# A change to a kernel

A Trainium2 kernel in raw Bass. Each change is traced through the code before it is run; then its result is given, and at the end why.

## The inputs

From the reference program:

~~~python
kernel_name = 'mk_early_fusion_d1_tok_img1024_r4_94a5b7'
~~~

The reference program's inputs, by name, type and shape:

~~~text
x: float32 [64, 3, 96, 96]
txt: float32 [64, 77, 256]
L0_tok_W: float32 [256, 768]
L0_tok_b: float32 [256]
L0_tok_cls_token: float32 [1, 1, 256]
L0_tok_pos_enc: float32 [1, 37, 256]
L0_attn_Wq: float32 [256, 256]
L0_attn_bq: float32 [256]
L0_attn_Wk: float32 [256, 256]
L0_attn_bk: float32 [256]
L0_attn_Wv: float32 [256, 256]
L0_attn_bv: float32 [256]
L0_attn_Wo: float32 [256, 256]
L0_attn_bo: float32 [256]
L0_ffn_gate_w: float32 [8, 256]
L0_ffn_w_gate: float32 [8, 128, 256]
L0_ffn_w_up: float32 [8, 128, 256]
L0_ffn_w_down: float32 [8, 256, 128]
~~~

## The kernel

This version passes the check below. Parts that the changes do not touch are left out, as marked.

~~~python
from contextlib import ExitStack
import numpy as np
import concourse.bass as bass
from concourse import mybir
F32 = mybir.dt.float32
F32R = mybir.dt.float32r
BF16 = mybir.dt.bfloat16
I32 = mybir.dt.int32
U32 = mybir.dt.uint32
ALU = mybir.AluOpType
ACT = mybir.ActivationFunctionType
AX_X = mybir.AxisListType.X
P = 128
IMAGES = 64
PAIRS = IMAGES // 2
PATCHES = 36
CLS_AT = PATCHES
TXT = 77
TOK = PATCHES + 1 + TXT
TOKENS = IMAGES * TOK
D = 256
KC = D // P
# ... lines 23 to 25 left out
DH = D // HEADS
HPC = P // DH
KVW = P + HPC
EXPERTS = 8
INNER = 128
# ... lines 31 to 37 stand in the diff
POS_N, POS_LOW = PATCHES + 3, 64
POS_K = POS_LOW + 48
TILES = (TOKENS + EXPERTS * (P - 1)) // P
NO_TOKEN = 1 << 20
EARLY_PAIRS = 23
# ... lines 43 to 48 left out
CONSTS = {
    "c_ident": (P, P), "c_earlier": (TOK, TOK), "c_mask": (P, KVW), "c_weight8": (TOK, EXPERTS),
# ... lines 51 to 56 left out
KGW = D + EXPERTS
RANK_AT, EARLY_AT = KC * KVW, 320
# ... lines 59 to 62 left out
DROP_W = KGW + D + D
X_RING = 3
class Turn:
# ... lines 66 to 78 left out
    def slot(self, ring):
        return self.c % ring
    def rounds(self, ring, back=0):
        return self.m * (self.unroll // ring) + (self.c - back) // ring + 1
def build(nc, x, txt, w_tok, pos, wq, bq, wkgv, wo, wo_rows, bias, drop, bias_kv, bo_col, wgu_in, wdown_in, ids, consts, slots, out):
    scratch = nc.dram_tensor("sorted_rows", (EXPERTS * REGION + P, ROW), F32, kind="Internal").ap()
    with ExitStack() as ctx:
        def sb(name, shape, dt=F32, at=ctx):
            return at.enter_context(nc.sbuf_tensor(name, shape, dt))
        def parts(name, shape, at=ctx):
# ... lines 89 to 94 left out
        wq_hi, wq_lo = parts("wq", [P, KC, D])
        wkgv_hi, wkgv_lo = parts("wkgv", [P, KC, KGW + D])
        wo_hi, wo_lo = parts("wo", [P, KC, KGW])
        wgu = sb("wgu", [P, EXPERTS, KC, 2 * INNER])
        bq_s = sb("bq_s", [P, KC])
# ... lines 100 to 102 left out
        bias_bf = sb("bias_bf", [P, KGW], BF16)
# ... lines 104 to 112 left out
        con, at = {}, 0
# ... lines 114 to 122 left out
        stats1 = sb("stats1", [TOK, 2, 6])
# ... lines 124 to 129 left out
        xnT_hi, xnT_lo = parts("xnT", [P, 2, KC, QW])
# ... lines 131 to 144 left out
        with ExitStack() as room:
# ... lines 146 to 148 left out
            pos_r = sb("pos_r", [POS_K, SEL_W + D], F32R, room)
            w_tok_hi, w_tok_lo = parts("w_tok", [P, FC, D], room)
            bias_s = sb("bias_s", [BIAS_R, KGW], at=room)
            drop_s = sb("drop_s", [P, DROP_W], at=room)
            bias_kv_s = sb("bias_kv_s", [1, 2 * D], at=room)
# ... lines 154 to 162 stand in the diff
            v_sb = sb("v_sb", [TOK, 2, KC, KVW], at=room)
            kv_sb = sb("kv_sb", [P, 2, KC, KVW], at=room)
            den = sb("den", [TOK, 2, HEADS], at=room)
            z = sb("z", [TOK, 2, HEADS], at=room)
            attn = sb("attn", [TOK, 2, D], at=room)
# ... lines 168 to 179 left out
            first = sb("first", [TOK, 2], at=room)
# ... lines 181 to 193 left out
        sizes = [4 * X_UNIT, FC * D, KC * (KGW + D), KC * D, KC * KGW, KC * D]
# ... lines 195 to 201 left out
        b_att = ps("b_att", [P, 2, 512])
        b_w = ps("b_w", [P, 2, 512])
        b_t = ps("b_t", [P, 512])
        b_x, b_gu = (b_v[:, :], b_t[:, :]), (b_kg[:, 0, :], b_kg[:, 1, :])
        def turn_a_bank(m):
            return (b_w, b_att)[m.slot(2)][:, 0, 0:DUO * P]
        def down_bank(m):
            return (b_w, b_att)[m.slot(2)][:, 1, 0:DUO * D]
        gate_mean, wo_gates, bo_gate = b_v[:, 0:EXPERTS], b_v[:, EXPERTS:3 * EXPERTS], b_v[0:BIAS_R, 3 * EXPERTS:4 * EXPERTS]
        def turn_attn_bank(p):
            return b_t if p < PAIRS - 1 else b_att[:, 0, :]
        def out_banks(p):
            return b_w if p < PAIRS - 1 else b_att
        def rank_bank(p):
            return b_att[0:TOK, int(p == PAIRS - 3), RANK_AT:RANK_AT + 2 * EXPERTS]
        early_held, early_ends = b_att[0:EXPERTS, 0, EARLY_AT:EARLY_AT + 1], b_att[0:1, 0, EARLY_AT:EARLY_AT + ENDS_W]
# ... lines 218 to 223 stand in the diff
        def tiles_of(m):
            return [Turn(0, DUO * m.n + k) for k in range(DUO)]
        s_const = sem("s_const")
        s_tokw = sem("s_tokw")
        s_tokw2 = sem("s_tokw2")
# ... lines 229 to 239 left out
        s_posb = sem("s_posb")
# ... lines 241 to 250 left out
        stats1_done = sem("stats1_done")
        mv1_ready = sem("mv1_ready")
# ... lines 253 to 255 left out
        xnT_hi_ready = sem("xnT_hi_ready")
        xnT_lo_ready = sem("xnT_lo_ready")
        q_done = sem("q_done")
        q_parts = sem("q_parts")
        q_ready = sem("q_ready")
# ... lines 261 to 267 left out
        apply_done = sem("apply_done")
# ... lines 269 to 273 left out
        attnT_lo_ready = sem("attnT_lo_ready")
# ... lines 275 to 287 left out
        logits_ready = sem("logits_ready")
# ... lines 289 to 325 left out
        def straight(steps, step):
            for i in steps:
                step(Turn(0, i))
# ... lines 329 to 335 left out
        def units(eng, unit, order):
            for what in order:
# ... lines 338 to 341 left out
                elif isinstance(what, int):
# ... lines 343 to 345 left out
        def row_pieces(pairs):
            pieces = []
            for image in range(2 * pairs[0], 2 * pairs[-1] + 2):
                first, end = image * PATCHES, (image + 1) * PATCHES
                for t in range(first // P, (end - 1) // P + 1):
                    pieces.append((image, t, max(first, t * P), min(end, (t + 1) * P)))
            return pieces
        def pos_bank(n):
            return (b_w[:, 0, :], b_w[:, 1, :], b_t[:, :], b_v[:, :], b_kg[:, 1, :])[n]
        def patch_bank(t):
            bank = (b_att, b_kg)[(t.c // 2) % 2]
# ... lines 357 to 359 left out
        def _(sp):
# ... lines 361 to 365 left out
            def load_text(n):
                p = Turn(0, n)
                if p.had(2):
                    sp.wait_ge(mv1_ready, p.upto(2))
                sp.dma_start(rows_all[CLS_AT + 1:TOK, 2 * n:2 * n + 2, 0:D],
                             txt[:, 2 * n:2 * n + 2]).then_inc(s_in[p.slot(2)], 16)
            def patch_rows(k):
                for image, t, first, end in row_pieces(ROW_SETS[k]):
                    at = first - image * PATCHES
                    sp.wait_ge(patches_ready, t + 1)
                    sp.dma_start(rows_all[at:at + end - first, image, 0:D],
                                 patch_out[first - t * P:end - t * P, t]).then_inc(patch_in[k], 16)
# ... lines 378 to 380 left out
            def load_down(n):
# ... lines 382 to 384 left out
                half = slice(n * EXPERTS // 2, (n + 1) * EXPERTS // 2)
                sp.dma_start(wdown[:, half], wdown_in.rearrange("p (e d) -> p e d", e=EXPERTS)[:, half]).then_inc(s_down_w, 16)
            def cls_rows(n):
                half = slice(n * IMAGES // 2, (n + 1) * IMAGES // 2)
# ... lines 389 to 402 left out
            sp.dma_start(bq_s[:], bq).then_inc(s_small, 16)
# ... lines 404 to 479 left out
        def _(pool):
            G = nc.gpsimd
            def rstd1_of(p):
                k = p % 8
                pool.wait_ge(s_prep, 1)
                pool.wait_ge(mv1_ready, p + 1)
                if p >= 1:
                    pool.wait_ge(rstd1_step, 5 * p)
                if p >= 8:
                    pool.wait_ge(logits_ready, p - 7)
                G.tensor_scalar(ve1[:, 0, :], mv1[:, p % 2, :, 1], LN_EPS, None, ALU.add).then_inc(rstd1_step, 1)
                G.tensor_scalar(ve1[:, 1, :], mv1[:, p % 2, :, 0], -1.0, None, ALU.mult).then_inc(rstd1_step, 1)
                pool.wait_ge(rstd1_step, 5 * p + 2)
                G.tensor_tensor(rstd1[:, k, :], ve1[:, 0, :], half_neg[0:TOK, :], ALU.pow).then_inc(rstd1_step, 1)
                pool.wait_ge(rstd1_step, 5 * p + 3)
                G.tensor_tensor(shift1[:, k, :], ve1[:, 1, :], rstd1[:, k, :], ALU.mult).then_inc(rstd1_step, 1)
                G.tensor_tensor(spread1[:, k, :], ve1[:, 0, :], rstd1[:, k, :], ALU.mult).then_inc(rstd1_step, 1)
            def rstd2_of(p):
# ... lines 498 to 505 left out
                G.tensor_scalar(ve2[:], mv2[:, k, :, 1], LN_EPS, None, ALU.add).then_inc(rstd2_step, 1)
# ... lines 507 to 519 left out
            def count_chosen(p):
# ... lines 521 to 524 left out
                G.tensor_tensor(so_far[0:TOK, (p + 1) % 2], so_far[0:TOK, p % 2], chosen[:, p % 2],
                                ALU.add).then_inc(so_far_ready, 1)
            def scatter(p):
# ... lines 528 to 530 left out
                G.tensor_scalar(route_w[:], tanh_top[:, p % 2, :], 1.0, 0.5, ALU.add, ALU.mult).then_inc(field_step, 1)
# ... lines 532 to 539 left out
                        out=scratch[0:EXPERTS * REGION, :],
                        out_offset=bass.IndirectOffsetOnAxis(ap=place[:, k, b:b + 1], axis=0),
                        in_=rows[:, k, b, :], in_offset=None).then_inc(scattered[k], 16)
            def step(i):
                if 0 <= i - 3:
# ... lines 545 to 552 stand in the diff
            done = [0]
            def bias_link(ins):
                ins.then_inc(bias_step, 1)
                done[0] += 1
                pool.wait_ge(bias_step, done[0])
            def bias_parts(columns):
                for r, first in enumerate(BIAS_ROWS):
                    below = slice(first, BIAS_R)
                    whole, part = bias_s[below, columns], bias_bf[below, columns]
                    bias_link(G.tensor_copy(part, whole))
                    if r < 2:
                        rest = slice(BIAS_ROWS[r + 1], BIAS_R)
# ... lines 565 to 572 left out
            bias_parts(slice(0, D))
            pool.wait_ge(s_weights, 16 * WEIGHT_DMAS)
            drop_first(wkgv_k[:, :, D:KGW], slice(D, KGW)).then_inc(dropped, 1)
            drop_first(wkgv_k[:, :, 0:D], slice(0, D)).then_inc(dropped, 1)
            drop_first(wkgv_k[:, :, KGW:], slice(KGW, KGW + D)).then_inc(dropped, 1)
            pool.wait_ge(dropped, 2)
            G.tensor_scalar(wkgv_k[0:1, 0, 0:D], bias_kv_s[:, 0:D], 1.0, None, ALU.add).then_inc(dropped, 1)
            pool.wait_ge(dropped, 4)
            G.tensor_copy(wkgv_k[0:1, 0, KGW:], bias_kv_s[:, D:]).then_inc(dropped, 1)
# ... lines 582 to 591 stand in the diff
            count_chosen(PAIRS - 2)
            scatter(PAIRS - 3)
            count_chosen(PAIRS - 1)
            rstd2_of(PAIRS - 2)
            top_value(PAIRS - 2)
# ... lines 597 to 612 left out
        def _(act):
            S = nc.scalar
            def unit(u):
# ... lines 616 to 619 left out
                S.copy(xp_hi[:, u.slot(X_RING)].rearrange("p f n -> p (f n)"), x_in[:, k * X_UNIT:(k + 1) * X_UNIT]).then_inc(x_hi_ready, 1)
            def turned(bank=b_t):
                return bank[:, 0:4 * TOK].rearrange("p (k t) -> p k t", k=KC)
            def attention_high(p):
# ... lines 624 to 626 left out
                S.copy(attnT_hi[:], turned(turn_attn_bank(p))).then_inc(attnT_hi_ready, 1)
            def tanh(p):
# ... lines 629 to 631 left out
                S.activation(tanh_top[:, p % 2, :], top_n[:, p % 2, :], ACT.Tanh, scale=0.5).then_inc(tanh_ready, 1)
            def centred(p):
                act.wait_ge(rstd2_step, 5 * p + 2)
                for b in range(2):
                    last = S.activation(rows[:, p % 4, b, 0:D], rows[:, p % 4, b, 0:D], ACT.Identity,
                                        bias=mean_neg[:, p % 4, b:b + 1])
                last.then_inc(centred_ready, 1)
            def normalised(p):
                act.wait_ge(rstd1_step, 5 * p + 5)
                if p >= 1:
                    act.wait_ge(turn_done, p)
                for b in range(2):
                    last = S.activation(xn[:, b, 1:], rows_all[0:TOK, 2 * p + b, 1:D], ACT.Identity,
                                        bias=shift1[:, p % 8, b:b + 1], scale=rstd1[:, p % 8, b:b + 1])
                last.then_inc(xn_ready, 1)
            def keys(p):
                act.wait_ge(kg_done, p + 1)
                if p >= 4:
                    act.wait_ge(logits_ready, p - 3)
                S.copy(gate_part[:, p % 4], b_kg[0:TOK, :, D:KGW]).then_inc(gate_part_ready, 1)
                if p >= 1:
                    act.wait_ge(k_ready, p)
                S.activation(k_exp[:], b_kg[0:TOK, :, 0:D], ACT.Exp, bias=one_neg[0:TOK, :]).then_inc(kv_parts, 1)
            def values(p):
# ... lines 656 to 658 left out
                S.copy(v_sb[:, :, :, 0:P].rearrange("p b k e -> p (b k) e"),
                       b_v[0:TOK, :].rearrange("p (a e) -> p a e", e=P)).then_inc(v_ready, 1)
            def denominators(p):
                act.wait_ge(apply_done, p + 1)
                if p >= 1:
                    act.wait_ge(z_done, p)
                heads = b_att[0:TOK, :, 0:KC * KVW].rearrange("p b (k w) -> p b k w", k=KC)
                S.activation(den[:].rearrange("p b (k h) -> p b k h", k=KC), heads[:, :, :, P:KVW], ACT.Identity,
# ... lines 667 to 702 stand in the diff
                S.copy(w_tok_hi[:, half].rearrange("p f d -> p (f d)"), w_tok_raw[:, at]).then_inc(w_hi, 1)
            def positions(n):
                act.wait_ge(pos_done, n + 2)
                S.copy(posb[:, 2 * n:2 * n + 2].rearrange("p t d -> p (t d)"), pos_bank(n)).then_inc(posb_ready, 1)
            def positions_last():
                act.wait_ge(pos_done, 1)
                S.copy(posb[:, POS_TILES - 1], pos_bank(4)[:, 0:D]).then_inc(posb_ready, 1)
                S.copy(cls_row[:], pos_bank(4)[0:1, D:2 * D]).then_inc(posb_ready, 1)
            def weight_high(n):
# ... lines 712 to 716 left out
                raw, hi = ((wkgv_raw, wkgv_hi), (wq_raw, wq_hi), (wo_raw, wo_hi))[n]
                S.copy(hi[:].rearrange("p k d -> p (k d)"), raw).then_inc(weight_hi, 1)
            act.wait_ge(bias_step, 1)
            for row in BIAS_ROWS:
                act.dma_start(bias_s[row:row + 1, :], bias).then_inc(s_bias, 16)
# ... lines 722 to 729 left out
            positions(2)
            unit(Turn(0, 3))
            positions(3)
            for n in range(4, PT):
                unit(Turn(0, n))
# ... lines 735 to 740 stand in the diff
            def duo_step(j):
                if (j - 1).within(DUOS):
                    m = j - 1
                    act.wait_ge(turn_a_done, m.upto())
                    if m.had(3):
                        act.wait_ge(down_done, m.upto(3))
                    S.copy(duo(actT, m, 3), turn_a_bank(m).rearrange("p (t n) -> p t n", t=DUO)).then_inc(actT_ready, 1)
                if j.within(DUOS):
                    m = j
                    act.wait_ge(gu_done, m.upto())
                    for t in tiles_of(m):
                        last = S.activation(silu_g[:, t.slot(4)], b_gu[m.slot(2)][:, t.slot(2) * D:t.slot(2) * D + INNER], ACT.Silu,
                                            scale=rows_all[:, t.n, GAIN:GAIN + 1])
                    last.then_inc(silu_ready, 1)
                if (j + 2).within(DUOS):
                    m = j + 2
                    act.wait_ge(turn_x_done, m.upto())
                    S.copy(duo(xsT, m, 3).rearrange("p t k n -> p (t k n)"), b_x[m.slot(2)]).then_inc(xsT_ready, 1)
            attention_high(PAIRS - 2)
            S.activation(silu_ahead[:], bq_s[:, 0:1], ACT.Silu)
# ... lines 761 to 773 left out
        def _(dve):
            V = nc.vector
            def low(to, whole, high):
                return V.tensor_tensor(to, whole, high.bitcast(F32), ALU.subtract)
# ... lines 778 to 783 left out
            V.memset(xn[:, :, 0:1], 1.0)
            V.memset(ones_bf[:], 1.0).then_inc(s_prep, 1)
            def w_tok_part(h):
                half, at = slice(h * FC // 2, (h + 1) * FC // 2), slice(h * FC // 2 * D, (h + 1) * FC // 2 * D)
                dve.wait_ge(w_hi, h + 1)
# ... lines 789 to 798 stand in the diff
                low(pos_r[POS_LOW:, SEL_W:], pos_s[POS_LOW:, SEL_W:], pos_r[POS_LOW:, SEL_W:]).then_inc(pos_split, 1)
            def tables():
                dve.wait_ge(s_const, 16 * CONST_DMAS)
                V.tensor_copy(earlier[:], con["c_earlier"])
                for k in range(2):
                    last = V.tensor_copy(so_far[:, k], con["c_region"].rearrange("p (b e) -> p b e", b=2))
                last.then_inc(s_posb, 1)
            def patches_out(t):
# ... lines 807 to 809 left out
                V.tensor_tensor(patch_out[:, t.n], patch_bank(t), posb[:, t.n % POS_TILES], ALU.add).then_inc(patches_ready, 1)
            def unit(u):
                k = u.slot(4)
                dve.wait_ge(x_hi_ready, u.upto())
                low(xp_lo[:, u.slot(X_RING)].rearrange("p f n -> p (f n)"), x_in[:, k * X_UNIT:(k + 1) * X_UNIT],
# ... lines 815 to 817 left out
            def stats(src, to, mv, done, ready, p):
                for b in range(2):
                    last = V.bn_stats(to[:, b, :], src(b))
                last.then_inc(done, 1)
                dve.wait_ge(done, p + 1)
                for b in range(2):
                    last = V.bn_aggr(mv[:, b, :], to[:, b, :])
                last.then_inc(ready, 1)
            def turned(bank=b_t):
                return bank[:, 0:4 * TOK].rearrange("p (k t) -> p k t", k=KC)
            def stats_1(p):
                for k, pairs in enumerate(ROW_SETS):
                    if p == pairs[0]:
                        dve.wait_ge(patch_in[k], 16 * len(row_pieces(pairs)))
                if p == 0:
                    dve.wait_ge(s_cls_rows, 16)
                if p == PAIRS // 2:
                    dve.wait_ge(s_cls_rows, 32)
                dve.wait_ge(s_in[p % 2], 16 * (p // 2 + 1))
                if p >= 2:
                    dve.wait_ge(rstd1_step, 5 * (p - 1))
# ... lines 839 to 845 stand in the diff
            def masked(p):
                dve.wait_ge(kvm_done, p + 1)
                if p >= 1:
                    dve.wait_ge(apply_done, p)
                V.tensor_tensor(kv_sb[:].rearrange("p b k w -> p (b k) w"),
# ... lines 851 to 861 stand in the diff
                    dve.wait_ge(kvm_done, p)
                V.scalar_tensor_tensor(k_sb[:], k_exp[:], 1.0, b_kg[0:TOK, :, 0:D], ALU.min, ALU.max).then_inc(k_ready, 1)
            def residual(p):
                dve.wait_ge(wo_done, p + 1)
                if p >= 4:
                    dve.wait_ge(scattered[p % 4], 32 * (p // 4))
                V.tensor_tensor(rows[:, p % 4, :, 0:D], out_banks(p)[0:TOK, :, 0:D],
                                rows_all[0:TOK, 2 * p:2 * p + 2, 0:D], ALU.add).then_inc(h2_ready, 1)
            def gate_logits(p):
                dve.wait_ge(wo_done, p + 1)
                dve.wait_ge(gate_part_ready, p + 1)
                for b in range(2):
                    last = V.scalar_tensor_tensor(logits[:, p % 2, b, :], out_banks(p)[0:TOK, b, D:KGW], rstd1[:, p % 8, b:b + 1],
                                                  gate_part[:, p % 4, b, :], ALU.mult, ALU.add)
                last.then_inc(logits_ready, 1)
# ... lines 877 to 881 left out
            def attention(p):
# ... lines 883 to 885 left out
                dve.wait_ge(apply_done, p + 1)
                if p >= 1:
                    dve.wait_ge(turn_attn_done, p)
                heads = b_att[0:TOK, :, 0:KC * KVW].rearrange("p b (k w) -> p b k w", k=KC)
# ... lines 890 to 896 left out
            def route(p):
                dve.wait_ge(logits_ready, p + 1)
# ... lines 899 to 907 left out
                V.tensor_reduce(first[:], ranked[:], AX_X, ALU.max).then_inc(first_ready, 1)
# ... lines 909 to 912 left out
                V.tensor_tensor(chosen[:, p % 2], ranked[:],
                                first[:].rearrange("p (b a) -> p b a", a=1).to_broadcast([TOK, 2, EXPERTS]),
                                ALU.is_equal).then_inc(chosen_ready, 1)
            def places(p):
# ... lines 917 to 923 left out
                for b in range(2):
                    last = V.tensor_tensor_reduce(place_e[:, b, :], rank_bank(p)[:, b * EXPERTS:(b + 1) * EXPERTS],
                                                  chosen[:, p % 2, b, :], 1.0, 0.0, ALU.mult, ALU.add,
# ... lines 927 to 937 left out
            def early_ends_out():
# ... lines 939 to 941 left out
                early_link(V.tensor_scalar(early_f[:, 1:2], early_before, -1.0, float(EARLY_TILES), ALU.mult, ALU.add), 4)
            def over_slots(ap):
                return ap.rearrange("p (a e) -> p a e", a=1).to_broadcast([1, EARLY_TILES, EXPERTS])
            def early_slots():
# ... lines 946 to 948 left out
                V.tensor_reduce(slot_e[:], past[:], AX_X, ALU.add)
                early_link(V.tensor_tensor(past_n[:], past[:], over_slots(ends[:, 0, EXPERTS:2 * EXPERTS]), ALU.mult), 7)
            def early_rows():
                early_link(V.tensor_reduce(slot_s[:], past_n[:], AX_X, ALU.add), 8)
                early_link(V.scalar_tensor_tensor(slot_r[:], slot_s[:], -float(P), slots_s[:, EARLY_TILES * EXPERTS:],
                                                  ALU.mult, ALU.add), 9)
                early_link(V.scalar_tensor_tensor(slot_r2[:], slot_e[:], float(REGION), slot_r[:], ALU.mult, ALU.add), 10)
                V.tensor_copy(slot_row[:, 0:EARLY_TILES], slot_r2[:])
                V.tensor_copy(slot_expert[:, 0:EARLY_TILES], slot_e[:]).then_inc(early_ready, 1)
            def step(i):
                if 0 <= i - 1:
                    masked(i - 1)
                if i == EARLY_PAIRS + 4:
                    early_count()
                if i == EARLY_PAIRS + 5:
                    early_ends_out()
                if 0 <= i - 4:
                    places(i - 4)
                if i == EARLY_PAIRS + 5:
                    early_slots()
                if i == EARLY_PAIRS + 6:
# ... lines 970 to 990 stand in the diff
                dve.wait_ge(gate_pe, 1)
                V.tensor_tensor(gate_c[:], wkgv_k[:, :, D:KGW], gate_mean.rearrange("p (k e) -> p k e", k=1).to_broadcast([P, KC, EXPERTS]),
                                ALU.subtract).then_inc(gate_step, 1)
            def gate_columns():
                dve.wait_ge(gate_pe, 2)
                dve.wait_ge(s_bias, 16 * len(BIAS_ROWS))
                V.tensor_copy(wo_gate, wo_gates.rearrange("p (k e) -> p k e", k=KC)).then_inc(gate_step, 1)
                V.tensor_copy(bias_s[:, D:KGW], bo_gate).then_inc(bo_gate_ready, 1)
            def weight_low(n):
                whole, high, to = ((wkgv_raw, wkgv_hi, wkgv_lo), (wq_raw, wq_hi, wq_lo), (wo_raw, wo_hi, wo_lo))[n]
                dve.wait_ge(weight_hi, n + 1)
                low(to[:].rearrange("p k d -> p (k d)"), whole, high[:].rearrange("p k d -> p (k d)")).then_inc(weight_step, 1)
            def room_setup():
                for n in (PT - 2, PT - 1):
                    patches_out(Turn(0, n))
                dve.wait_ge(patches_ready, PT)
                V.memset(v_sb[:, :, :, P:], 1.0)
# ... lines 1008 to 1015 stand in the diff
                if j.within(DUOS):
                    m = j
                    dve.wait_ge(silu_ready, m.upto())
                    if m.had(2):
                        dve.wait_ge(turn_a_done, m.upto(2))
# ... lines 1021 to 1025 left out
                if (j - 1).within(DUOS):
# ... lines 1027 to 1031 left out
                    for t in tiles_of(m):
                        at = t.slot(2) * D
                        last = V.scalar_tensor_tensor(result[:, t.slot(RESULT_RING)], rows_all[:, t.n, 0:D], rows_all[:, t.n, MEAN:MEAN + 1],
                                                      down_bank(m)[:, at:at + D], ALU.add, ALU.add)
# ... lines 1036 to 1039 left out
            def late_count():
                dve.wait_ge(table_pe, 1)
                V.tensor_copy(tail_at[:], region_ends).then_inc(table_ready, 1)
                table_link(V.tensor_scalar(held_i[:, 0:1], region_end, con["c_regcol"][:, 0:1], float(P - 1), ALU.subtract, ALU.add), 1)
# ... lines 1044 to 1046 left out
            def late_slots():
# ... lines 1048 to 1051 left out
                V.tensor_reduce(slot_e[:], past[:], AX_X, ALU.add)
                table_link(V.tensor_tensor(past_n[:], past[:], over_slots(ends[:, 1, EXPERTS:2 * EXPERTS]), ALU.mult), 7)
            def late_rows():
                table_link(V.tensor_reduce(slot_s[:], past_n[:], AX_X, ALU.add), 8)
                table_link(V.scalar_tensor_tensor(slot_r[:], slot_s[:], -float(P), slots_s[:, EARLY_TILES * EXPERTS:],
                                                  ALU.mult, ALU.add), 9)
                table_link(V.scalar_tensor_tensor(slot_r2[:], slot_e[:], float(REGION), slot_r[:], ALU.mult, ALU.add), 10)
                V.tensor_scalar(slot_row[:, EARLY_TILES:], slot_r2[:], ends[:, 1, 2 * EXPERTS:], float(EXPERTS * REGION),
                                ALU.add, ALU.min)
                V.tensor_scalar(slot_expert[:, EARLY_TILES:], slot_e[:], float(EXPERTS - 1), None, ALU.min).then_inc(table_ready, 1)
# ... lines 1062 to 1068 stand in the diff
            gate_logits(PAIRS - 2)
            places(PAIRS - 3)
            route(PAIRS - 2)
            attention_low(PAIRS - 1)
            stats_2(PAIRS - 2)
# ... lines 1074 to 1086 left out
        def _(pe):
            T = nc.tensor
            def product(to, left, right, start, stop):
                (left_hi, left_lo), (right_hi, right_lo) = left, right
                T.matmul(to, left_hi, right_hi, start=start, stop=False)
                T.matmul(to, left_hi, right_lo, start=False, stop=False)
                return T.matmul(to, left_lo, right_hi, start=False, stop=stop)
            def unit(u):
# ... lines 1095 to 1098 left out
                for f in range(FC):
                    if u.fixed and u.n == 0 and f % (FC // 2) == 0:
                        pe.wait_ge(w_lo, f // (FC // 2) + 1)
                    last = product(patch_bank(u), (xp_hi[:, xk, f, :], xp_lo[:, xk, f, :]),
                                   (w_tok_hi[:, f, :], w_tok_lo[:, f, :]), f == 0, f == FC - 1)
                last.then_inc(unit_done, 1)
            def rank(p):
# ... lines 1106 to 1110 left out
                elif p == PAIRS - 3:
# ... lines 1112 to 1114 left out
                if p == PAIRS - 2:
                    pe.wait_ge(attnT_lo_ready, PAIRS)
                if p == PAIRS - 1:
                    pe.wait_ge(logits_ready, PAIRS)
                ranks = rank_bank(p)
                T.matmul(ranks, earlier[:], chosen[:, p % 2].rearrange("p b e -> p (b e)"), start=True, stop=False)
                T.matmul(ranks[:, EXPERTS:], ones_bf[0:TOK, :], chosen[:, p % 2, 0, :], start=False, stop=False)
                for b in range(2):
                    last = T.matmul(ranks, ones_bf[:, :], so_far[:, p % 2, b:b + 1, :].to_broadcast([P, 2, EXPERTS]),
                                    start=False, stop=(b == 1))
                last.then_inc(rank_done, 1)
            def key_value(p):
# ... lines 1127 to 1131 left out
                    pe.wait_ge(attn_ready, p)
                for b in range(2):
                    for c in range(KC):
                        last = T.matmul(b_att[:, b, c * KVW:(c + 1) * KVW], k_sb[:, b, c * P:(c + 1) * P],
                                        v_sb[:, b, c, :], start=True, stop=True)
# ... lines 1137 to 1143 stand in the diff
                    for b in range(2):
# ... lines 1145 to 1152 stand in the diff
                    pe.wait_ge(gate_part_ready, p)
# ... lines 1154 to 1173 stand in the diff
                    to = out_banks(p)[0:TOK, b, 0:KGW]
                    T.matmul(to, ones_bf[:], bias_bf[:], start=True, stop=False)
                    for c in range(KC):
                        at = slice(b * TOK, (b + 1) * TOK)
                        last = product(to, (attnT_hi[:, c, at], attnT_lo[:, c, at]), (wo_hi[:, c, :], wo_lo[:, c, :]),
                                       False, c == KC - 1)
# ... lines 1180 to 1197 stand in the diff
                    for b in range(2):
# ... lines 1199 to 1214 stand in the diff
                pe.wait_ge(attn_ready, EARLY_PAIRS + 3)
                for b in range(2):
                    last = T.matmul(early_held, so_far[:, EARLY_PAIRS % 2, b, :], ones_bf[:, 0:1], start=(b == 0), stop=(b == 1))
                last.then_inc(early_pe, 1)
            def early_slots():
                pe.wait_ge(early_chain, 3)
                pe.wait_ge(attn_ready, EARLY_PAIRS + 4)
                T.matmul(early_ends, early_f[:, 0:1], con["c_tri"], start=True, stop=True)
                T.matmul(early_before, con["c_before"], early_f[:, 0:1], start=True, stop=True).then_inc(early_pe, 1)
            def step(i):
                if i == EARLY_PAIRS + 4:
                    early_count()
                if i == EARLY_PAIRS + 5:
                    early_slots()
                if 0 <= i - 4:
                    rank(i - 4)
                if 0 <= i - 1:
                    key_value(i - 1)
# ... lines 1233 to 1247 stand in the diff
                pe.wait_ge(posb_ready, 6)
                for k in range(KC):
                    last = T.matmul(gate_mean, average[:], wkgv_k[:, k, D:KGW], start=(k == 0), stop=(k == KC - 1))
                last.then_inc(gate_pe, 1)
            def gate_weights():
                pe.wait_ge(gate_step, 1)
                for c in range(KC):
                    for k in range(KC):
                        at = k * D + c * P
                        T.matmul(wo_gates[:, c * EXPERTS:(c + 1) * EXPERTS], wo_rows_s[:, at:at + P], gate_c[:, k, :],
                                 start=(k == 0), stop=(k == KC - 1))
                for k in range(KC):
                    last = T.matmul(bo_gate, bo_s[:, k, :], gate_c[:, k, :], start=(k == 0), stop=(k == KC - 1))
# ... lines 1261 to 1267 stand in the diff
                return T.matmul(bank[:, at:at + D], pos_r[:, start:start + P], pos_r[:, SEL_W:], start=True, stop=True)
            def positions():
                pe.wait_ge(pos_split, 2)
                position(POS_TILES - 1, pos_bank(4), 0)
                T.matmul(pos_bank(4)[0:1, D:2 * D], pos_r[:, SEL_W - 1:SEL_W], pos_r[:, SEL_W:],
                         start=True, stop=True).then_inc(pos_done, 1)
                for n in range(4):
                    position(2 * n, pos_bank(n), 0)
# ... lines 1276 to 1283 stand in the diff
            for i in range(PAIRS):
                step(i)
            expert_of = [[pe.alloc_register(f"expert{g}_{k}") for k in range(EXPERT_LOAD)] for g in range(2)]
            def load_experts(g):
                if g * EXPERT_LOAD < EARLY_TILES:
# ... lines 1289 to 1294 left out
            def gate_up(m, n):
                t = tiles_of(m)[n]
                e, to = expert(t), b_gu[m.slot(2)][:, n * D:n * D + 2 * INNER]
                for k in range(KC):
                    last = T.matmul(to, xsT[:, t.slot(6), k, :], wgu[:, bass.ds(e, 1), k, :], start=(k == 0), stop=(k == KC - 1))
                return last
            def turn_act(m):
                pe.wait_ge(act_ready, m.upto())
                if m.n == 0:
                    pe.wait_ge(logits_ready, PAIRS - 1)
                if m.n == 1:
                    pe.wait_ge(place_ready, PAIRS)
                for t in tiles_of(m):
                    last = T.transpose(turn_a_bank(m)[:, t.slot(2) * P:(t.slot(2) + 1) * P], act_u[:, t.slot(4)], ident)
                last.then_inc(turn_a_done, 1)
            def turn_rows(m):
                if m.n == 0:
                    pe.wait_ge(v_ready, PAIRS)
                if m.n == 1:
                    pe.wait_ge(attnT_lo_ready, PAIRS - 1)
                pe.wait_ge(row_loaded[m.n % 4], 16 * DUO * (m.n // 4 + 1))
                for t in tiles_of(m):
                    for k in range(KC):
                        at = (t.slot(2) * KC + k) * P
                        last = T.transpose(b_x[m.slot(2)][:, at:at + P], rows_all[:, t.n, k * P:(k + 1) * P], ident)
                last.then_inc(turn_x_done, 1)
            def down(m):
# ... lines 1322 to 1326 left out
                for t in tiles_of(m):
                    e = expert(t)
                    last = T.matmul(down_bank(m)[:, t.slot(2) * D:(t.slot(2) + 1) * D], actT[:, t.slot(6)],
# ... lines 1330 to 1352 left out
            def late_count():
                pe.wait_ge(so_far_ready, PAIRS)
                for b in range(2):
                    T.matmul(region_ends, ones_bf[:, 0:1], so_far[:, PAIRS % 2, b, :], start=(b == 0), stop=(b == 1))
                for b in range(2):
                    last = T.matmul(region_end, so_far[:, PAIRS % 2, b, :], ones_bf[:, 0:1], start=(b == 0), stop=(b == 1))
                last.then_inc(table_pe, 1)
            def late_slots():
                pe.wait_ge(table_step, 4)
                T.matmul(tile_ends, tiles_f[:, 1:2], con["c_tri"], start=True, stop=False)
                T.matmul(tile_ends, early_f[:, 2:3], con["c_gap"], start=False, stop=True).then_inc(table_pe, 1)
# ... lines 1364 to 1401 left out
    packed, at = np.zeros((P, CONST_W), f), 0
# ... lines 1403 to 1420 left out
def biases(bo):
    s = zeros(1, KGW)
    s[0, 0:D] = bo
    return s
def bias_columns(bo):
    s = zeros(P, KC, BIAS_R)
    for row in BIAS_ROWS:
        s[:, :, row] = bo.reshape(KC, P).T
# ... lines 1429 to 1432 left out
    at = np.concatenate([np.arange(1, PATCHES + 1), [0], np.arange(PATCHES + 1, TOK)])
    return (np.arange(IMAGES)[None, :] * TOK + at[:, None]).astype(np.int32)
def kernel(**inputs):
# ... lines 1436 to 1444 left out
    layout = {
        "x": patches.transpose(0, 3, 2, 1).reshape(PT, P, -1),
        "txt": v["txt"].transpose(1, 0, 2),
        "w_tok": chunks(v["tok_W"].T).reshape(P, -1),
        "pos": stacked(_np.concatenate([selectors(), _np.concatenate([
            v["tok_pos_enc"][0, 1:], v["tok_b"][None], v["tok_cls_token"].reshape(1, D), v["tok_pos_enc"][0, 0:1]])], axis=1)),
        "wq": chunks(v["attn_Wq"].T).reshape(P, -1),
        "bq": v["attn_bq"].reshape(KC, P).T,
        "wkgv": chunks(_np.concatenate([v["attn_Wk"].T, v["ffn_gate_w"].T, v["attn_Wv"].T], axis=1)).reshape(P, -1),
        "wo": chunks(_np.concatenate([v["attn_Wo"].T, zeros(D, EXPERTS)], axis=1)).reshape(P, -1),
        "wo_rows": chunks(v["attn_Wo"]).reshape(P, -1),
        "bias": biases(v["attn_bo"]),
# ... lines 1457 to 1476 left out
~~~

## The check

Each version is built for the chip and then run in the instruction-level simulator with its race detector on. The run must end, and the outputs must be finite and agree with the reference within bounds. A version can fail by a data race, a semaphore race, a deadlock, NaN or inf, wrong values, a read of memory that it has not written, or a refusal by the build. The simulator fills memory that was never written with NaN and refuses most reads of bytes that still belong to an earlier tile.

## Change 1, to the kernel above

~~~diff
--- before.py
+++ after.py
@@ -31,7 +31,8 @@
 REGION = TOKENS + P
 ROW = D + 4
 MEAN, GAIN, ID = D, D + 1, D + 2
-QW = 256
+GROUP = 2
+QW = GROUP * 2 * TOK
 PT = IMAGES * PATCHES // P
 POS_TILES = 9
 SEL_W = P + PATCHES + 1
@@ -154,9 +155,9 @@
             bo_s = sb("bo_s", [P, KC, BIAS_R], at=room)
             average = sb("average", [P, P], at=room)
         with ExitStack() as room:
-            q_exp = sb("q_exp", [P, KC, 2 * TOK], at=room)
-            q_relu = sb("q_relu", [P, KC, 2 * TOK], at=room)
-            qT = sb("qT", [P, KC, 2 * TOK], at=room)
+            q_exp = sb("q_exp", [P, QW], at=room)
+            q_relu = sb("q_relu", [P, QW], at=room)
+            qT = sb("qT", [P, 2, KC, QW], at=room)
             k_exp = sb("k_exp", [TOK, 2, D], at=room)
             k_sb = sb("k_sb", [TOK, 2, D], at=room)
             gate_part = sb("gate_part", [TOK, 4, 2, EXPERTS], at=room)
@@ -218,6 +219,9 @@
         early_before = b_att[0:EXPERTS, 0, EARLY_AT + 32:EARLY_AT + 33]
         region_ends, region_end = b_att[0:1, 1, RANK_AT:RANK_AT + EXPERTS], b_att[0:EXPERTS, 1, EARLY_AT:EARLY_AT + 1]
         tile_ends = b_att[0:1, 1, EARLY_AT + 32:EARLY_AT + 32 + ENDS_W]
+        def of_pair(ring, p):
+            first = p % GROUP * 2 * TOK
+            return ring[:, p // GROUP % 2, :, first:first + 2 * TOK]
         def duo(ring, m, rounds=2):
             first = m.slot(rounds) * DUO
             return ring[:, first:first + DUO]
@@ -545,8 +549,8 @@
                     rstd2_of(i - 3)
                 if 0 <= i - 4:
                     scatter(i - 4)
-                if 0 <= i + 2 < PAIRS:
-                    rstd1_of(i + 2)
+                if 0 <= i + 3 < PAIRS:
+                    rstd1_of(i + 3)
                 if 0 <= i - 3:
                     top_value(i - 3)
                     count_chosen(i - 3)
@@ -582,10 +586,11 @@
             drop_first(wq_k, slice(KGW + D, DROP_W)).then_inc(dropped, 1)
             pool.wait_ge(bo_gate_ready, 1)
             bias_parts(slice(D, KGW))
+            step(-3)
             step(-2)
             step(-1)
             pool.wait_ge(s_const, 16 * CONST_DMAS)
-            pool.wait_ge(s_posb, 2)
+            pool.wait_ge(s_posb, 1)
             pool.wait_ge(patches_ready, PT)
             for i in range(PAIRS + 1):
                 step(i)
@@ -667,36 +672,37 @@
                              bias=z_eps[0:TOK, :]).then_inc(den_done, 1)
             def tokens_high(p):
                 act.wait_ge(turn_done, p + 1)
-                if p >= 2:
-                    act.wait_ge(q_done, p - 1)
-                S.copy(xnT_hi[:, p % 2, :, 0:2 * TOK], turned()).then_inc(xnT_hi_ready, 1)
-            def queries(p):
-                act.wait_ge(q_done, p + 1)
-                if p >= 1:
-                    act.wait_ge(q_ready, p)
-                for c in range(KC):
-                    at = b_w[:, c, 0:2 * TOK]
-                    S.activation(q_exp[:, c, :], at, ACT.Exp, bias=bq_s[:, c:c + 1])
-                    last = S.activation(q_relu[:, c, :], at, ACT.Relu, bias=bq_s[:, c:c + 1])
-                last.then_inc(q_parts, 1)
+                if p >= 4:
+                    act.wait_ge(q_done, p - 2)
+                S.copy(of_pair(xnT_hi, p), turned()).then_inc(xnT_hi_ready, 1)
+            def queries(h):
+                c = h % KC
+                act.wait_ge(q_done, h + 1)
+                if h >= 1:
+                    act.wait_ge(q_ready, h)
+                S.activation(q_exp[:], b_w[:, c, 0:QW], ACT.Exp, bias=bq_s[:, c:c + 1])
+                S.activation(q_relu[:], b_w[:, c, 0:QW], ACT.Relu, bias=bq_s[:, c:c + 1]).then_inc(q_parts, 1)
             def step(i):
                 if 0 <= i - 2:
                     attention_high(i - 2)
                 if 0 <= i - 4:
                     tanh(i - 4)
-                if 0 <= i + 1 < PAIRS:
-                    normalised(i + 1)
+                if 0 <= i + 2 < PAIRS:
+                    normalised(i + 2)
                 if 0 <= i:
                     keys(i)
+                if i == 0:
+                    queries(0)
+                if 0 <= i:
                     values(i)
+                if 0 <= i + 2 < PAIRS:
+                    tokens_high(i + 2)
                 if 0 <= i - 3:
                     centred(i - 3)
                 if 0 <= i - 1:
                     denominators(i - 1)
-                if 0 <= i + 1 < PAIRS:
-                    tokens_high(i + 1)
-                if 0 <= i:
-                    queries(i)
+                if 0 <= i < PAIRS - 1:
+                    queries(i + 1)
             def w_tok_part(h, arrived):
                 half, at = slice(h * FC // 2, (h + 1) * FC // 2), slice(h * FC // 2 * D, (h + 1) * FC // 2 * D)
                 act.wait_ge(arrived, 16)
@@ -735,6 +741,7 @@
                 if 12 <= n < 15:
                     weight_high(n - 12)
             act.wait_ge(s_small, 16 * SMALL_DMAS)
+            step(-2)
             step(-1)
             for i in range(PAIRS):
                 step(i)
@@ -789,10 +796,6 @@
                 low(w_tok_lo[:, half].rearrange("p f d -> p (f d)"), w_tok_raw[:, at],
                     w_tok_hi[:, half].rearrange("p f d -> p (f d)")).then_inc(w_lo, 1)
             def position():
-                for k in range(2):
-                    V.memset(xnT_hi[:, k, :, 2 * TOK:].bitcast(F32), 0.0)
-                    last = V.memset(xnT_lo[:, k, :, 2 * TOK:].bitcast(F32), 0.0)
-                last.then_inc(s_posb, 1)
                 dve.wait_ge(s_pos, 16)
                 V.tensor_copy(pos_r[:], pos_s[:]).then_inc(pos_split, 1)
                 dve.wait_ge(pos_split, 1)
@@ -839,7 +842,7 @@
                 stats(lambda b: rows_all[0:TOK, 2 * p + b, 0:D], stats1, mv1[:, p % 2], stats1_done, mv1_ready, p)
             def tokens_low(p):
                 dve.wait_ge(xnT_hi_ready, p + 1)
-                low(xnT_lo[:, p % 2, :, 0:2 * TOK], turned(), xnT_hi[:, p % 2, :, 0:2 * TOK]).then_inc(xnT_lo_ready, 1)
+                low(of_pair(xnT_lo, p), turned(), of_pair(xnT_hi, p)).then_inc(xnT_lo_ready, 1)
             def attention_low(p):
                 dve.wait_ge(attnT_hi_ready, p + 1)
                 low(attnT_lo[:], turned(turn_attn_bank(p)), attnT_hi[:]).then_inc(attnT_lo_ready, 1)
@@ -851,11 +854,12 @@
                                 b_att[:, :, 0:KC * KVW].rearrange("p b (k w) -> p b k w", k=KC),
                                 mask.rearrange("p (a w) -> p a w", a=1).to_broadcast([P, 2 * KC, KVW]),
                                 ALU.mult).then_inc(kv_ready, 1)
-            def queries(p):
-                dve.wait_ge(q_parts, p + 1)
-                if p >= 1:
-                    dve.wait_ge(apply_done, p)
-                V.scalar_tensor_tensor(qT[:], q_exp[:], 1.0, q_relu[:], ALU.min, ALU.add).then_inc(q_ready, 1)
+            def queries(h):
+                g = h // KC
+                dve.wait_ge(q_parts, h + 1)
+                if g >= 2:
+                    dve.wait_ge(apply_done, GROUP * (g - 1))
+                V.scalar_tensor_tensor(qT[:, g % 2, h % KC], q_exp[:], 1.0, q_relu[:], ALU.min, ALU.add).then_inc(q_ready, 1)
             def keys(p):
                 dve.wait_ge(kv_parts, p + 1)
                 if p >= 1:
@@ -970,21 +974,21 @@
                     early_rows()
                 if 0 <= i - 2:
                     attention_low(i - 2)
-                if 0 <= i - 1:
-                    queries(i - 1)
-                if 0 <= i + 2 < PAIRS:
-                    stats_1(i + 2)
+                if 0 <= i:
+                    queries(i)
+                if 0 <= i + 3 < PAIRS:
+                    stats_1(i + 3)
                 if 0 <= i - 3:
                     route(i - 3)
                 if 0 <= i:
                     keys(i)
+                if 0 <= i + 2 < PAIRS:
+                    tokens_low(i + 2)
                 if 0 <= i - 2:
                     residual(i - 2)
                     gate_logits(i - 2)
                 if 0 <= i - 1:
                     attention(i - 1)
-                if 0 <= i + 1 < PAIRS:
-                    tokens_low(i + 1)
                 if 0 <= i - 2:
                     stats_2(i - 2)
             def gate_centred():
@@ -1008,8 +1012,9 @@
                 V.memset(rows[:, :, :, ID + 1:], 0.0).then_inc(room_ready, 1)
             units(dve, unit, [
                 position, lambda: w_tok_part(0), 0, lambda: w_tok_part(1), 1, 2, 3, 4, 5, tables, *range(6, 10),
-                gate_centred, 10, 11, gate_columns, 12, lambda: weight_low(0), 13, lambda: weight_low(1), lambda: step(-2), 14,
-                lambda: weight_low(2), 15, 16, 17, lambda: step(-1), room_setup])
+                gate_centred, 10, 11, gate_columns, 12, lambda: weight_low(0), 13, lambda: weight_low(1), lambda: stats_1(0), 14,
+                lambda: weight_low(2), lambda: stats_1(1), 15, 16, 17, lambda: tokens_low(0), lambda: stats_1(2),
+                lambda: tokens_low(1), room_setup])
             for i in range(PAIRS):
                 step(i)
             def duo_step(j):
@@ -1062,7 +1067,6 @@
             masked(PAIRS - 1)
             places(PAIRS - 4)
             attention_low(PAIRS - 2)
-            queries(PAIRS - 1)
             route(PAIRS - 3)
             attention(PAIRS - 1)
             residual(PAIRS - 2)
@@ -1137,7 +1141,7 @@
                 last.then_inc(kvm_done, 1)
             def turn_attention(p):
                 pe.wait_ge(attn_ready, p + 1)
-                pe.wait_ge(xnT_lo_ready, min(p + 3, PAIRS))
+                pe.wait_ge(xnT_lo_ready, min(p + 4, PAIRS))
                 if p == PAIRS - 1:
                     pe.wait_ge(attnT_lo_ready, p)
                 for c in range(KC):
@@ -1145,8 +1149,10 @@
                         at = (2 * c + b) * TOK
                         last = T.transpose(turn_attn_bank(p)[:, at:at + TOK], attn[:, b, c * P:(c + 1) * P], ident[0:TOK, 0:TOK])
                 last.then_inc(turn_attn_done, 1)
-            def project(p):
-                k_, tokens = p % 2, [slice(b * TOK, (b + 1) * TOK) for b in range(2)]
+            def tokens_of(p, b, k):
+                at = slice(b * TOK, (b + 1) * TOK)
+                return of_pair(xnT_hi, p)[:, k, at], of_pair(xnT_lo, p)[:, k, at]
+            def project_keys(p):
                 pe.wait_ge(xnT_lo_ready, p + 1)
                 if p >= 1:
                     pe.wait_ge(k_ready, p)
@@ -1154,20 +1160,19 @@
                 for b in range(2):
                     to = b_kg[0:TOK, b, 0:KGW]
                     for k in range(KC):
-                        last = product(to, (xnT_hi[:, k_, k, tokens[b]], xnT_lo[:, k_, k, tokens[b]]),
-                                       (wkgv_hi[:, k, 0:KGW], wkgv_lo[:, k, 0:KGW]), k == 0, k == KC - 1)
+                        last = product(to, tokens_of(p, b, k), (wkgv_hi[:, k, 0:KGW], wkgv_lo[:, k, 0:KGW]), k == 0, k == KC - 1)
                 last.then_inc(kg_done, 1)
+            def project_values(p):
                 if p >= 1:
                     pe.wait_ge(v_ready, p)
                 for b in range(2):
                     to = b_v[0:TOK, b * D:(b + 1) * D]
                     for k in range(KC):
-                        last = product(to, (xnT_hi[:, k_, k, tokens[b]], xnT_lo[:, k_, k, tokens[b]]),
-                                       (wkgv_hi[:, k, KGW:], wkgv_lo[:, k, KGW:]), k == 0, k == KC - 1)
+                        last = product(to, tokens_of(p, b, k), (wkgv_hi[:, k, KGW:], wkgv_lo[:, k, KGW:]), k == 0, k == KC - 1)
                 last.then_inc(kvp_done, 1)
             def project_out(p):
                 pe.wait_ge(attnT_lo_ready, p + 1)
-                pe.wait_ge(q_parts, min(p + 2, PAIRS))
+                pe.wait_ge(q_parts, min(p + 3, PAIRS))
                 if p == PAIRS - 1:
                     pe.wait_ge(place_ready, p - 1)
                 for b in range(2):
@@ -1180,18 +1185,18 @@
                 last.then_inc(wo_done, 1)
             def apply(p):
                 pe.wait_ge(kv_ready, p + 1)
-                pe.wait_ge(q_ready, p + 1)
+                pe.wait_ge(q_ready, KC * (p // GROUP + 1))
                 if p >= 3:
                     pe.wait_ge(place_ready, p - 2)
                 for b in range(2):
                     for c in range(KC):
-                        last = T.matmul(b_att[0:TOK, b, c * KVW:(c + 1) * KVW], qT[:, c, b * TOK:(b + 1) * TOK],
+                        last = T.matmul(b_att[0:TOK, b, c * KVW:(c + 1) * KVW], of_pair(qT, p)[:, c, b * TOK:(b + 1) * TOK],
                                         kv_sb[:, b, c, :], start=True, stop=True)
                 last.then_inc(apply_done, 1)
             def turn_tokens(p):
                 pe.wait_ge(xn_ready, p + 1)
-                if p >= 3:
-                    pe.wait_ge(attnT_lo_ready, p - 2)
+                if p >= 4:
+                    pe.wait_ge(attnT_lo_ready, p - 3)
                 elif p >= 1:
                     pe.wait_ge(xnT_lo_ready, p)
                 for k in range(KC):
@@ -1199,16 +1204,17 @@
                         at = (2 * k + b) * TOK
                         last = T.transpose(b_t[:, at:at + TOK], xn[:, b, k * P:(k + 1) * P], ident[0:TOK, 0:TOK])
                 last.then_inc(turn_done, 1)
-            def queries(p):
-                if p >= 2:
-                    pe.wait_ge(logits_ready, p - 1)
-                elif p == 1:
+            def queries(h):
+                g, c = h // KC, h % KC
+                pe.wait_ge(xnT_lo_ready, GROUP * (g + 1))
+                if h >= 3:
+                    pe.wait_ge(logits_ready, h - 2)
+                elif h == 2:
                     pe.wait_ge(q_parts, 1)
-                for c in range(KC):
-                    for k in range(KC):
-                        w = slice(c * P, (c + 1) * P)
-                        last = product(b_w[:, c, 0:QW], (wq_hi[:, k, w], wq_lo[:, k, w]),
-                                       (xnT_hi[:, p % 2, k, :], xnT_lo[:, p % 2, k, :]), k == 0, k == KC - 1)
+                w = slice(c * P, (c + 1) * P)
+                for k in range(KC):
+                    last = product(b_w[:, c, 0:QW], (wq_hi[:, k, w], wq_lo[:, k, w]),
+                                   (xnT_hi[:, g % 2, k, :], xnT_lo[:, g % 2, k, :]), k == 0, k == KC - 1)
                 last.then_inc(q_done, 1)
             def early_count():
                 pe.wait_ge(so_far_ready, EARLY_PAIRS)
@@ -1233,15 +1239,19 @@
                 if 0 <= i - 2:
                     turn_attention(i - 2)
                 if 0 <= i:
-                    project(i)
+                    project_keys(i)
+                if i == 0:
+                    queries(0)
+                if 0 <= i:
+                    project_values(i)
+                if 0 <= i + 2 < PAIRS:
+                    turn_tokens(i + 2)
                 if 0 <= i - 2:
                     project_out(i - 2)
                 if 0 <= i - 1:
                     apply(i - 1)
-                if 0 <= i + 1 < PAIRS:
-                    turn_tokens(i + 1)
-                if 0 <= i:
-                    queries(i)
+                if 0 <= i < PAIRS - 1:
+                    queries(i + 1)
             def gate_centre():
                 pe.wait_ge(s_prep, 1)
                 pe.wait_ge(dropped, 1)
@@ -1261,7 +1271,6 @@
                 last.then_inc(gate_pe, 1)
             def early_step(n):
                 pe.wait_ge(s_const, 16 * CONST_DMAS)
-                pe.wait_ge(s_posb, 1)
                 step(n)
             def position(t, bank, at):
                 start = t * P % PATCHES
@@ -1276,8 +1285,8 @@
                     position(2 * n + 1, pos_bank(n), D).then_inc(pos_done, 1)
             positions()
             units(pe, unit, [0, 1, 2, lambda: pe.wait_ge(posb_ready, 2), *range(3, 9), gate_centre, 9, 10, gate_weights,
-                             *range(11, 17), lambda: early_step(-1), 17])
-            pe.wait_ge(s_posb, 2)
+                             *range(11, 16), lambda: early_step(-2), 16, lambda: early_step(-1), 17])
+            pe.wait_ge(s_posb, 1)
             pe.wait_ge(weight_step, 3)
             pe.wait_ge(bias_step, 12)
             pe.wait_ge(patches_ready, PT)
~~~

### Trace

1. The hunks in order, without judgement.
- Constants: `QW` goes from 256 to 2·2·114 = 456.
- Room: `q_exp` and `q_relu` become [P, 456]. `qT` becomes [P, 2, KC, 456].
- `of_pair` is new: ring index p//2%2, columns p%2·228.
- Pool: `rstd1_of` runs one pair earlier, `step(-3)` is added, and the `s_posb` wait drops to 1.
- ACT: `tokens_high` uses four pair slots and waits `q_done`. `queries(h)` works per column half, and `step(-2)` is added.
- DVE: the pad memset and its `s_posb` increment are gone. `tokens_low`, `queries`, the step order, the setup list and the tail change.
- PE: `turn_attention`, `turn_tokens`, the split `project`, `project_out`, `apply`, `queries(h)`, `step` and `early_step` change.

2. Shapes. h runs 0..31, with g = h//2 and c = h%2. `b_w[:, c, 0:QW]` is 456 fp32 = 1824 bytes, inside one 2 KiB bank, as the Trainium skill's PSUM page demands of one matmul output. `of_pair(xnT_hi, p)` is [P, 2, 228], which matches `turned()`. `qT[:, g % 2, h % KC]` is [P, 456], which matches `q_exp[:]`. All operands are legal for their engines.

3. Space. `xnT_hi` and `xnT_lo` grow 4096 → 7296 bytes each, `qT` 1824 → 7296, and `q_exp`/`q_relu` stay at 1824. Growth is 6400 + 5472 = 11872 bytes per partition. `rows_all`, `FC` and other sizes are left out, so no total can be formed.

4. Is any byte of `xnT` read unwritten now that the memset is gone? `queries(h)` reads all 456 columns of ring g%2 after `xnT_lo_ready >= GROUP * (g + 1)`, meaning pairs 2g and 2g+1 are both written. For h=0 that is 2. The columns 0:228 and 228:456 leave no gap.

5. `s_posb`: the only printed increment left is in `tables()`, after the `so_far` copies. Pool and PE now wait for 1, so that value means tables are done. `early_step` lost its wait, which guarded only the memset.

6. Overwriting `xnT`. `tokens_high(p)`, p ≥ 4, waits `q_done >= p - 2`, so `queries(p-3)` is done. For p=4 the old reader pair 0 was read by h=0,1, and `q_done` 2 covers both. For p=5, pair 1 needs 2 and gets 3. PE issues `project_values(p-4)` before `queries(p-3)` in step p-4, and the skill's TensorE page says matmuls complete in program order. `tokens_low` follows `xnT_hi_ready`, so the low ring is covered too.

7. `q_exp`/`q_relu` reuse: ACT waits `q_ready >= h`. `qT` reuse: DVE at g ≥ 2 waits `apply_done >= 2(g-1)`. For g=2 this is 2, so pairs 0 and 1 are applied. `apply(p)` waits `q_ready >= 2(p//2+1)`. For p=2 this is 4, supplied by h=2,3. DVE runs `queries(3)` in step 3, fed by ACT step 2.

8. Bank `b_w`.
- Step 0: PE writes h=0 and h=1.
- Step 1: h=2 rewrites bank 0 after `q_parts >= 1`.
- Step 2: `project_out(0)` waits `q_parts >= 3`. Then h=3 waits `logits_ready >= 1`, so `gate_logits(0)` and the earlier residual have read the bank.
- Middle, step 10: `project_out(8)` waits `q_parts` 11 (h=0..10), and h=11 waits `logits_ready` 9.
- Last: step 30 issues h=31 after `logits_ready` 29. Step 31 runs `project_out(29)` after `q_parts` 32.

Before the change `queries(31)` at step 31 waited `logits_ready` 30. What now keeps `project_out(30)` off `b_w` while `gate_logits(29)` reads? It waits `attnT_lo_ready >= 31`. DVE issues `attention_low(30)` in its tail, after step 31's `gate_logits(29)`. The skill calls VectorE's queue strict FIFO, and `attention_low(30)` reads the result of an ACT copy several instructions later, so the order holds.

9. Bank `b_t`. `turn_attention(i-2)` at step i waits `xnT_lo_ready >= i+2`, so `tokens_low(i+1)` from step i-1 has read it. `turn_tokens(i+2)` waits `attnT_lo_ready >= i-1`, so pair i-2's halves are read. For p=1,2,3 it waits `xnT_lo_ready >= p`. At p=3 (step 1) no attention has used `b_t` yet. All turns are ordered.

10. `rstd1` ring and `mv1`. `rstd1_of(8)` runs in Pool step 5 after `logits_ready` 1. `stats_1(p)` waits `rstd1_step >= 5(p-1)` before it rewrites `mv1[:, p%2]`. Both close.

11. Steady-state cycle, step i.
- ACT: `normalised(i+2)` needs Pool step i-1 and `turn_tokens(i+1)` of PE step i-1.
- PE: `turn_tokens(i+2)`, then `queries(i+1)` needs `tokens_low(i+2)` when i is odd. DVE runs that before `residual`, with no need of `queries(i+1)`.
- `queries(i+1)` also needs `gate_logits(i-2)`, which needs `project_out(i-2)`, earlier on PE.

Step 0: DVE's first instruction needs `q_parts` 1, which ACT reaches after `keys(0)`, and this needs only PE's `project_keys(0)`. PE's `queries(0)` needs `xnT_lo_ready` 2 from DVE's setup. ACT's `queries(1)` needs `q_ready` 1 and PE's h=1. No cycle.

12. Setup cycle. PE: 15, `early_step(-2)`, 16, `early_step(-1)`, 17. `turn_tokens(0)` needs `xn_ready` 1, hence ACT past unit 17. Its `xp` slot 17%3 = 2 was freed by unit 14, already done. `rstd1_of(0)` in Pool `step(-3)` needs `stats_1(0)`, before DVE unit 14. `early_step(-1)` needs `xnT_lo_ready` 1. DVE reaches `tokens_low(0)` after its unit 17, which by `room_setup`'s remaining two tiles drains at most tile 15, already multiplied. Then `stats_1(2)` needs `rstd1_step` 5, and `tokens_low(1)` needs `turn_done` 2. `room_setup` follows unit 17 on PE. The engines agree.

13. `stats_1(1)`, now earlier, and `stats_1(2)` come before `patches_out(16)` and `patches_out(17)`. Could their data be held behind those tiles? Pairs 1 and 2 use patch rows 72..215, tiles 0 and 1. A wait on `patch_in[k]` occurs only if a set starts there, and `s_in[0]` must reach 32 for pair 2. `ROW_SETS` and SP's order of `load_text(2)` against `patch_rows` are left out. A late `load_text(2)` behind a wait for patches 18 would be a deadlock, but no printed line shows it.

14. Room reuse: `qT`'s growth moves `v_sb` and `rows`, which `room_setup` memsets. Could they now lie on `bias_s` while Pool reads it? `stats_1(2)` waits `rstd1_step >= 5`, whose increments follow Pool's `bias_parts(slice(D, KGW))`, each link waited on. Units on PE are covered by `patches_ready` PT. The first `q_exp` write follows `q_done` 1, after PE's `bias_step` 12 and `weight_step` 3.

15. Weighing. Each printed ring, bank and semaphore closes. The riskiest new access is `tokens_high(p)` over a slot that two pairs' queries share, closed by `act.wait_ge(q_done, p - 2)`. Next is `project_out(30)` after `queries` moved away, closed by `attnT_lo_ready`. Remaining risks are unseen: SP's order in step 13 (a deadlock) and the space total. The forecast is that it passes.

Verdict before the run: it passes the check (chance of passing: 75 in 100).

### Result

The version failed with a data race.

~~~text
RaceCondition: Single-core race (core 0)
WRITE(stats1) without proper synchronization with prior op READ(stats1) which is DVE instruction #49, but this WRITE is only synchronized with DVE instructions through #48.
Prior Instruction I-4052 : DVE BNStatsAggregate wait:S[stats1_done]>=1 out=[dt.float32@mv1_set:[[8, 114], [1, 2]]] in=[dt.float32@stats1_set:[[12, 114], [1, 6]]] 
Current Instruction I-4062 : DVE BNStats wait:S[s_in1]>=16 out=[dt.float32@stats1_set:[[12, 114], [1, 6]]] in=[dt.float32@rows_all_set+520:[[16640, 114], [1, 256]]] 
~~~

## Trying a fix

DVE #49 is pair 0's first `bn_aggr`, behind `stats1_done` 1. The current `bn_stats` is pair 1's: `s_in1`, and offset 520 is row 2 of 260 floats. It overwrites the single `stats1` buffer while ordered only through #48, the second `bn_stats`. Change 1 moved `stats_1(1)` earlier in setup, to before unit 15, and `stats_1(2)` into setup; between `stats_1(0)` and `stats_1(1)` stand only unit 14 and `weight_low(2)`, and nothing there waits for the aggregations. For `stats_1(2)`, `rstd1_step` 5 covers only pair 0, so pair 1's reads need cover too. Step 10 checked `mv1`, not `stats1`. A repair that keeps the single buffer can order pair p-1's two aggregations before pair p's first write. Their last increment makes `ready` equal p. Waiting inside `stats` covers all pairs and also `stats_2`, likely of the same form, whose tail spacing changed with `queries(PAIRS - 1)` gone.

~~~diff
--- before.py
+++ after.py
@@ -820,4 +820,6 @@
                     patches_out(u - 2)
             def stats(src, to, mv, done, ready, p):
+                if p >= 1:
+                    dve.wait_ge(ready, p)
                 for b in range(2):
                     last = V.bn_stats(to[:, b, :], src(b))
~~~

`ready` reaches p only after the previous pair's last `bn_aggr`, and VectorE is FIFO, so both reads of the statistics precede the next write. The count comes from earlier DVE instructions alone, so it adds no cycle and no space. The left-out head of `stats_2` likely passes consecutive pairs as `stats_1` does. What remains is a fault the first one hid: SP's order for `load_text(2)`, or another DVE buffer whose ordering rested on moved waits. A pass is more likely than not. Chance of passing: 77 in 100.

The patched version passed the check.

The run confirms that ordering each `bn_stats` after the previous pair's aggregates ends the race, and that no second fault stood behind it; the patched version was not run on a chip. The patch cures the fault and keeps the whole change. The waits for later pairs and for `stats_2`, whose head is left out, were not tested alone. A wait on `mv1_ready` in `stats_1` is another place to mend.

## Why change 1 failed

The deciding rule comes from the message: on VectorE, program order does not count as synchronization, so a rewrite there of an unringed buffer needs a wait or an explicit drain that covers its last read. Before the change, units 15 to 17 also stood between the first two calls. Their waits on PE for tiles issued after the aggregate likely covered it.

On a chip no harm is expected. The Trainium skill's VectorE page lets an op that is not held start before the pipe empties, but reports that one intervening DVE op removed even a stale read-after-write. Here several intervene.

The trace in hindsight. No step visited `stats1`. Step 10 took `stats_1` and closed only `mv1`, with "`stats_1(p)` waits `rstd1_step >= 5(p-1)`". That wait sits under `if p >= 2`, and it proves pair p-2's aggregate, not pair p-1's. Step 13 saw `stats_1(1)` move earlier but asked only whether its input data would arrive.

The printed setup list showed the gap, and `dve.wait_ge(done, p + 1)` inside `stats` already showed that this code orders DVE against itself.

For p=2, `tokens_low(0)` before `stats_1(2)` likely orders it: it needs `turn_tokens(0)`, which PE issues after its unit 15, and that unit needs DVE's unit 15, issued after pair 1's aggregates; the lines of PE's wait are left out. For p=3, `dve.wait_ge(patches_ready, PT)` in `room_setup` comes after `stats_1(2)` and would order it. Later pairs likely follow through `masked(i - 1)`. At p=1 nothing did: step 15's "Remaining risks are unseen" was false, since the code for this one was printed.

The deadlock feared in step 13 did not occur in the patched version, which keeps that order.

To carry over. When a change moves two calls that share one buffer, or one slot of a ring, closer together on one engine, find the wait between the last read of the first and the first write of the second, first trips included. On VectorE, program order alone does not satisfy this race detector.
